# A change to a kernel

A Trainium2 kernel in raw Bass. Each change is traced through the code before it is run; then its result is given, and at the end why.

## The inputs

From the reference program:

~~~python
kernel_name = 'mk_cond_seq_d1_seqx_r4_0b3fc7'
_drawn_inputs = setup_inputs
def setup_inputs(seed: int=0):
    np.random.seed(seed)
    _w = jnp.asarray
    def _rec_inputs():
        import jax
        import jax.numpy as jnp
        _rk = jax.random.key(seed)
        x = -0.0003929 + 0.9999 * jax.random.normal(jax.random.fold_in(_rk, 1), (128, 64, 256), jnp.float32)
        _lenS = 64 - jax.random.randint(jax.random.fold_in(_rk, 7), (128,), 0, max(1, 64 // 4) + 1, jnp.int32)
        _lenS2 = 64 - jax.random.randint(jax.random.fold_in(_rk, 8), (128,), 0, max(1, 64 // 4) + 1, jnp.int32)
        cond_256 = -0.0209273 + 1.04763 * jax.random.normal(jax.random.fold_in(_rk, 11), (128, 64), jnp.float32)
        return (x, cond_256)
    x, cond_256 = _rec_inputs()
    def _L0_cond_setup():
        import jax, jax.numpy as jnp
        import numpy as np
        EPS = 1e-06
        def act_quant(x):
            scale = 127.0 / jnp.clip(jnp.max(jnp.abs(x), axis=-1, keepdims=True), 1e-05, None)
            return jnp.clip(jnp.round(x * scale), -128.0, 127.0) / scale
        def weight_quant(w):
            scale = 1.0 / jnp.clip(jnp.mean(jnp.abs(w)), 1e-05, None)
            return jnp.clip(jnp.round(w * scale), -1.0, 1.0) / scale
        key = jax.random.key(seed)
        k0, k1, k2, k3, k4 = jax.random.split(key, 5)
        B, S, D, FF, C = (4, 1024, 256, 1024, 64)
        return {'x': jax.random.normal(k0, (B, S, D), jnp.float32), 'cond': jax.random.normal(k1, (B, C), jnp.float32), 'norm_w': jax.random.normal(k2, (D, C), jnp.float32) * 0.02, 'up_w': jax.random.normal(k3, (2 * FF, D), jnp.float32) * 0.02, 'down_w': jax.random.normal(k4, (D, FF), jnp.float32) * 0.02}
    _L0_cond_all = _L0_cond_setup()
    _L0_cond_in = {k: v for k, v in _L0_cond_all.items() if k in ('norm_w', 'up_w', 'down_w')}
    del _L0_cond_all
    return {'x': x, 'cond_256': cond_256, 'L0_cond_norm_w': _L0_cond_in['norm_w'], 'L0_cond_up_w': _L0_cond_in['up_w'], 'L0_cond_down_w': _L0_cond_in['down_w']}
def setup_inputs(seed=0):
    import zlib
    import numpy as np
    out = dict(_drawn_inputs(seed))
    spreads = {}
    factors = {'cond_256': 8.0, 'L0_cond_norm_w': 8.0}
    for name, (base, spread) in spreads.items():
        noise = np.random.default_rng([zlib.crc32(name.encode()), seed]).standard_normal(out[name].shape)
        drawn = base * np.exp(spread * noise) if base else spread * noise
        out[name] = jnp.asarray(drawn.astype(out[name].dtype))
    for name, factor in factors.items():
        out[name] = (out[name] * factor).astype(out[name].dtype)
    return out
~~~

## The kernel

This version passes the check below. Parts that the changes do not touch are left out, as marked.

~~~python
import concourse.bass as bass
from concourse import mybir
from contextlib import ExitStack
def cond_bitlinear_ffn(nc: bass.Bass, x, cond_norm, up_wT, down_wT, out):
    fp32, fp16, bf16 = mybir.dt.float32, mybir.dt.float16, mybir.dt.bfloat16
    int16, int32 = mybir.dt.int16, mybir.dt.int32
    ALU, ACT, AX = mybir.AluOpType, mybir.ActivationFunctionType, mybir.AxisListType
    P = 128
    B, S, D = x.shape
    C = cond_norm.shape[0]
    FF = down_wT.shape[0]
    KD = D // P
    NF = FF // P
    NG = 4
    TOK = NG * P
    NT = B * S // TOK
    G = NT * NG
    BT = TOK // S
    SP_B = P // BT
    CW = 512
    NJ = FF // CW
    VAL, GATE = 0, 1
    AHEAD = 2
    F32G = 2
    XS, HS, QS, US, HA = 6, 3, 6, 3, 4
    DEQ = 16
    EPS = 1e-6
    QMIN = 1e-5
    TINY = 1e-30
    TOP = 2.0 ** 10
    EXP_BITS = 0x7F800000
    x_tiles = x.rearrange("b s d -> (b s) d").rearrange("(t p n) d -> t p (n d)", p=P, n=NG)
    out_tiles = out.rearrange("b s d -> (b s) d").rearrange("(t p n) d -> t p (n d)", p=P, n=NG)
    def quantised(g):
        return max(0, min(G, g - (2 if g < 12 else 1 if g < 20 else 0)))
    def downed(g):
        behind = 5 if g < 16 else 4 if g < 24 else 3 if g < G else 0
        return max(0, min(G, g - behind))
    def hcount(g):
        return g + 1 - F32G
    scale_dram = nc.dram_tensor("scale_dram", [B, D], fp32).ap()
    ctx = ExitStack()
    with ctx:
        def sb(name, shape, dt):
            return ctx.enter_context(nc.sbuf_tensor(name, shape, dt))
        def pb(name, shape, dt=fp32):
            return ctx.enter_context(nc.psum_tensor(name, shape, dt))
        def sem(name):
            return ctx.enter_context(nc.semaphore(name))
        ident = sb("ident", [P, P], fp32)
# ... lines 51 to 55 left out
        cn_sb = sb("cn_sb", [C, B + D], fp32)
        cond_sb, norm_sb = cn_sb[:, 0:B], cn_sb[:, B:B + D]
        scaleT = sb("scaleT", [P, KD, BT], fp32)
        hT32 = sb("hT32", [P, F32G, KD, P], fp32)
        cond_rep = sb("cond_rep", [C, BT, SP_B], fp32)
        scale_nat = sb("scale_nat", [P, D], fp32)
        scale_tok = sb("scale_tok", [P, 2, D], fp32)
        maxima = sb("maxima", [P, 1 + 2 * NJ], fp32)
        top = sb("top", [4, NJ], fp32)
        top_low = sb("top_low", [4, NJ], fp32)
        top_pow = sb("top_pow", [4, NJ], fp32)
        top_diag = sb("top_diag", [4, NJ, 4], fp32)
        power = sb("power", [P, 1 + 2 * NJ], fp32)
        recip = sb("recip", [P, 1 + 2 * NJ], fp32)
        comp = sb("comp", [P, NJ, 2], fp32)
        w_in = sb("w_in", [P, NJ, 2, KD, CW], fp32)
        w_hi = sb("w_hi", [P, NJ, 2, KD, CW], fp16)
        w_lo = sb("w_lo", [P, NJ, 2, KD, CW], fp16)
        dw = sb("dw", [P, NF, D], fp32)
        dw_abs = sb("dw_abs", [P, NF, D], bf16)
        dw_int = sb("dw_int", [P, NF, D], int16)
        dw_q = sb("dw_q", [P, NF, D], bf16)
        dsum = sb("dsum", [P, 1], fp32)
# ... lines 79 to 81 left out
        x_sb = sb("x_sb", [P, XS, NG, D], fp32)
# ... lines 83 to 85 left out
        rms = sb("rms", [P, 2, NG], fp32)
        rms_s = sb("rms_s", [P, 2, NG], fp32)
# ... lines 88 to 102 left out
        ps_gate = [pb(f"ps_gate{i}", [P, CW]) for i in range(US)]
        ps_val = [pb(f"ps_val{i}", [P, CW]) for i in range(US)]
        ps_y = [pb(f"ps_y{i}", [P, CW]) for i in range(2)]
        ps_awake, ps_scaleT, ps_rep = ps_gate[2], ps_val[2], ps_val[2]
        ps_xT, ps_nat, ps_chain = ps_y[0], ps_y[1], ps_y[1]
        cond_loaded = sem("cond_loaded")
        w_loaded = [[sem(f"w_loaded{j}{s}") for s in range(2)] for j in range(NJ)]
        dw_loaded = sem("dw_loaded")
        x_first = [sem(f"x_first{i}") for i in range(F32G)]
        x_loaded = [sem(f"x_loaded{i}") for i in range(XS)]
        scale_stored = sem("scale_stored")
        scale_loaded = [sem(f"scale_loaded{i}") for i in range(2)]
        hT_loaded = [sem(f"hT_loaded{i}") for i in range(HS)]
        qT_loaded = [sem(f"qT_loaded{i}") for i in range(QS)]
        y_stored = [sem(f"y_stored{i}") for i in range(2)]
        const_ready = sem("const_ready")
        rms_step = sem("rms_step")
        rms_ready = sem("rms_ready")
        lo_ready = sem("lo_ready")
        y_summed = sem("y_summed")
        setup_step = sem("setup_step")
        rep_ready = sem("rep_ready")
        scaleT_ready = sem("scaleT_ready")
        hT32_ready = sem("hT32_ready")
        scale_ready = sem("scale_ready")
        scale0_ready = sem("scale0_ready")
        wmax_ready = sem("wmax_ready")
        top_ready = sem("top_ready")
        recip_ready = sem("recip_ready")
        comp_ready = sem("comp_ready")
        wlo_ready = sem("wlo_ready")
        drec_ready = sem("drec_ready")
        dw_ready = sem("dw_ready")
        rms_s_ready = sem("rms_s_ready")
        hmul_ready = sem("hmul_ready")
        h_ready = sem("h_ready")
# ... lines 139 to 163 left out
        row_ready = sem("row_ready")
        spread_ready = sem("spread_ready")
        dtotal_ready = sem("dtotal_ready")
        gate_ready = sem("gate_ready")
        val_ready = sem("val_ready")
        y_ready = sem("y_ready")
        block = ctx.enter_context(nc.Block())
        @block.sync
        def _(sp):
            def load_w(j, s):
                sp.dma_start(w_in[:, j, s, :, :], up_wT[:, j, s, :, :]).then_inc(w_loaded[j][s], 16)
            def load_x(t):
                if t >= XS:
                    sp.wait_ge(y_summed, NG * (t - XS + 1))
                sp.dma_start(x_sb[:, t % XS, :, :].rearrange("p n d -> p (n d)"), x_tiles[t, :, :])\
                    .then_inc(x_loaded[t % XS], 16)
            def load_scale(t):
                if t == 1:
                    sp.wait_ge(scale_stored, 16)
                if t >= 2:
                    sp.wait_ge(hmul_ready, hcount(NG * (t - 1) - 1))
                rows = scale_dram[BT * t:BT * (t + 1), :].unsqueeze(1).broadcast_to([BT, SP_B, D])
                sp.dma_start(scale_tok[:, t % 2, :], rows).then_inc(scale_loaded[t % 2], 16)
            def turn_h(g):
                i = g - F32G
                sp.wait_ge(lo_ready, hcount(g))
                if i >= HS:
                    sp.wait_ge(val_ready, NJ * (g - HS + 1))
                sp.dma_start_transpose(out=hT[:, i % HS, :, :, :].rearrange("p s k t -> p (s k) t"),
                                       in_=h_hl[:, g % 2, :, :].rearrange("p s d -> p (s d)"))\
                    .then_inc(hT_loaded[i % HS], 16)
            def turn_q(g):
                sp.wait_ge(q_ready, g + 1)
                if g >= QS:
                    sp.wait_ge(y_ready, g - QS + 1)
                sp.dma_start_transpose(out=qT[:, g % QS, :, :], in_=q_bf[:, g % 2, :])\
                    .then_inc(qT_loaded[g % QS], 16)
            def store(t):
                sp.wait_ge(y_summed, NG * (t + 1))
                sp.dma_start(out_tiles[t, :, :], y_out[:, t % 2, :, :].rearrange("p n d -> p (n d)"))\
                    .then_inc(y_stored[t % 2], 16)
            sp.dma_start(cn_sb[:, :], cond_norm).then_inc(cond_loaded, 16)
            load_w(0, GATE)
            load_w(0, VAL)
            sp.dma_start(x_sb[:, 0, F32G:NG, :].rearrange("p n d -> p (n d)"), x_tiles[0, :, F32G * D:NG * D])\
                .then_inc(x_loaded[0], 16)
            load_w(1, GATE)
            load_w(1, VAL)
            load_x(1)
            sp.wait_ge(scale_ready, 1)
            sp.dma_start(scale_dram, scale_nat[:, :]).then_inc(scale_stored, 16)
            turn_h(2)
            load_scale(1)
            turn_h(3)
            sp.dma_start(dw[:, :, :], down_wT.rearrange("(f p) d -> p f d", p=P)).then_inc(dw_loaded, 16)
            load_x(2)
            for g in range(F32G, G + 2):
# ... lines 221 to 244 left out
        def _(pool):
            def rms_of(t, lo=0, hi=NG):
                i = t + 1 if t or lo else 0
                pool.wait_ge(msq_ready, i + 1)
                nc.gpsimd.tensor_tensor(msq_eps[:, t % 2, lo:hi], msq[:, t % 2, lo:hi], eps[:, lo:hi], ALU.add)\
                    .then_inc(rms_step, 1)
                pool.wait_ge(rms_step, i + 1)
                if t >= 2:
                    pool.wait_ge(rms_s_ready, t - 1)
                if t == 2:
                    pool.wait_ge(h_ready, NJ * F32G)
                nc.gpsimd.tensor_tensor(rms[:, t % 2, lo:hi], msq_eps[:, t % 2, lo:hi], half_neg[:, lo:hi], ALU.pow)\
                    .then_inc(rms_ready, 1)
            def low_part(g):
                pool.wait_ge(hi_ready, hcount(g))
                nc.gpsimd.tensor_tensor(h_hl[:, g % 2, 1, :], h[:, g % 2, :], h_hl[:, g % 2, 0, :], ALU.subtract)\
                    .then_inc(lo_ready, 1)
            def sum_y(g):
                t, n = g // NG, g % NG
                if n == 0 and t >= 2:
                    pool.wait_ge(y_stored[t % 2], 16 * (t // 2))
                pool.wait_ge(y_scaled, g + 1)
                nc.gpsimd.tensor_tensor(y_out[:, t % 2, n, :], y_sc[:, g % 2, :], x_sb[:, t % XS, n, :], ALU.add)\
                    .then_inc(y_summed, 1)
            nc.gpsimd.memset(half_neg[:, :], -0.5).then_inc(const_ready, 1)
            nc.gpsimd.memset(eps[:, :], EPS).then_inc(const_ready, 1)
            nc.gpsimd.memset(ident[:, :], 0.0).then_inc(const_ready, 1)
            nc.gpsimd.memset(ones[:, :], 1.0).then_inc(const_ready, 1)
            pool.wait_ge(const_ready, 4)
            nc.gpsimd.affine_select(out=ident[:, :], in_=ident[:, :], compare_op=ALU.not_equal, fill=1.0,
                                    base=0, pattern=[[-1, P]], channel_multiplier=1).then_inc(const_ready, 1)
            nc.gpsimd.memset(tmax_last[:, :], QMIN).then_inc(identb_ready, 1)
            pool.wait_ge(const_ready, 5)
            nc.gpsimd.tensor_copy(ident_bf[:, :], ident[:, :]).then_inc(identb_ready, 1)
            rms_of(0, 0, F32G)
            rms_of(0, F32G, NG)
            low_part(2)
            low_part(3)
            rms_of(1)
            for g in range(F32G, G + 2):
                if g + AHEAD < G:
                    low_part(g + AHEAD)
                for i in range(downed(g - 2), min(downed(g - 1), G - 1)):
                    sum_y(i)
                if g % NG == 1 and g // NG + 1 < NT:
                    rms_of(g // NG + 1)
        @block.scalar
        def _(act):
            def square(t, n):
                if t == 0 and n < F32G:
                    act.wait_ge(x_first[n], 16)
                elif n == 0 or (t == 0 and n == F32G):
                    act.wait_ge(x_loaded[t % XS], 16 * (t // XS + 1))
                if n == 0 and t >= 2:
                    act.wait_ge(rms_ready, t)
                return nc.scalar.activation(squares_out[:, t % 2, n, :], x_sb[:, t % XS, n, :], ACT.Square,
                                            scale=D ** -0.5, accum_out=msq[:, t % 2, n:n + 1])
            def high_part(g):
                i = g - F32G
                act.wait_ge(hmul_ready, hcount(g))
                if i >= 2:
                    act.wait_ge(hT_loaded[(i - 2) % HS], 16 * ((i - 2) // HS + 1))
                nc.scalar.copy(h_hl[:, g % 2, 0, :], h[:, g % 2, :]).then_inc(hi_ready, 1)
            def w_high(j):
                act.wait_ge(recip_ready, 1 + j)
                for s in (GATE, VAL):
                    col = 1 + 2 * j + s
                    nc.scalar.activation(w_hi[:, j, s, :, :], w_in[:, j, s, :, :], ACT.Copy,
                                         scale=recip[:, col:col + 1]).then_inc(whi_ready, 1)
            def gelu(u):
                g, j = u // NJ, u % NJ
                if g < F32G:
                    act.wait_ge(rms_ready, 1)
                    scale = rms[:, 0, g:g + 1]
                else:
                    scale = comp[:, j, GATE:GATE + 1]
                if g == F32G:
                    act.wait_ge(comp_ready, j + 1)
                if u >= US:
                    act.wait_ge(h_ready, u - US + 1)
                act.wait_ge(gate_ready, u + 1)
                nc.scalar.activation(gel[:, u % US, :], ps_gate[u % US][:, :], ACT.Gelu, scale=scale)\
                    .then_inc(gelu_ready, 1)
            def last_take():
                act.wait_ge(last_turned[0], 1)
                nc.scalar.copy(qT[:, (G - 1) % QS, 0:NF // NJ, :].rearrange("p f t -> p (f t)"),
                               ps_gate[2][:, :].bitcast(bf16)[:, 0:CW]).then_inc(last_qT[0], 1)
            def scale_y(g):
                if g >= 2:
                    act.wait_ge(y_summed, g - 1)
                act.wait_ge(deq_ready, g + 1)
                act.wait_ge(y_ready, g + 1)
                nc.scalar.activation(y_sc[:, g % 2, :], ps_y[g % 2][:, 0:D], ACT.Copy,
                                     scale=deq[:, g % DEQ:g % DEQ + 1]).then_inc(y_scaled, 1)
            for n in range(F32G):
                nc.scalar.dma_start(x_sb[:, 0, n, :], x_tiles[0, :, n * D:(n + 1) * D]).then_inc(x_first[n], 16)
            act.wait_ge(const_ready, 1)
            nc.scalar.activation(table[:, :], half_neg[:, 0:1], ACT.Gelu).then_inc(table_ready, 1)
            square(0, 0)
            square(0, 1).then_inc(msq_ready, 1)
            square(0, 2)
            square(0, 3).then_inc(msq_ready, 1)
            gelu(0)
            gelu(1)
            w_high(0)
            high_part(2)
            square(1, 0)
            square(1, 1)
            gelu(2)
            high_part(3)
            square(1, 2)
            square(1, 3).then_inc(msq_ready, 1)
            w_high(1)
            for g in range(F32G, G + 2):
                if g <= G:
                    gelu(NJ * g - 1)
                if g + AHEAD < G:
                    high_part(g + AHEAD)
                for i in range(downed(g - 2), min(downed(g - 1), G - 1)):
# ... lines 364 to 366 left out
                if g == 3:
                    act.wait_ge(dw_loaded, 16)
                    nc.scalar.activation(dw_abs[:, :, :], dw[:, :, :], ACT.Abs, accum_out=dsum[:, :])\
                        .then_inc(dsum_ready, 1)
                if g == 5:
                    act.wait_ge(drec_ready, 1)
                    nc.scalar.activation(dw_int[:, :, :], dw[:, :, :], ACT.Copy, scale=drec[:, 0:1])\
                        .then_inc(dwint_ready, 1)
# ... lines 375 to 383 left out
        def _(dve):
            count = [0]
            def chain(ins):
                count[0] += 1
                ins.then_inc(setup_step, 1)
                dve.wait_ge(setup_step, count[0])
            def power_of_two(i, lo, hi):
                n = hi - lo
                dve.wait_ge(row_ready, i + 1)
                chain(nc.vector.tensor_reduce(top[0:n, i:i + 1], ps_chain[0:n, 0:P], AX.X, ALU.max))
                chain(nc.vector.tensor_scalar(top_low[0:n, i:i + 1], top[0:n, i:i + 1], TINY, 1.0 / TOP, ALU.max, ALU.mult))
                chain(nc.vector.tensor_scalar(top_pow[0:n, i:i + 1].bitcast(int32), top_low[0:n, i:i + 1].bitcast(int32),
                                              EXP_BITS, None, ALU.bitwise_and))
                nc.vector.tensor_scalar(top_diag[0:n, i, 0:n], ident[0:n, 0:n], top_pow[0:n, i:i + 1], None, ALU.mult)\
                    .then_inc(top_ready, 1)
            def take_power(i, lo, hi):
                dve.wait_ge(spread_ready, i + 1)
                nc.vector.reciprocal(recip[:, lo:hi], ps_chain[:, P:P + hi - lo]).then_inc(recip_ready, 1)
                chain(nc.vector.tensor_copy(power[:, lo:hi], ps_chain[:, P:P + hi - lo]))
            def weight_comp(j):
                lo = 1 + 2 * j
                nc.vector.tensor_scalar(comp[:, j, :], power[:, lo:lo + 2], power[:, 0:1], None, ALU.mult)\
                    .then_inc(comp_ready, 1)
            def first_scale():
                dve.wait_ge(scaleT_summed, 1)
                nc.vector.tensor_scalar(scaleT[:, :, :].rearrange("p k b -> p (k b)"), ps_scaleT[:, 0:KD * BT], 1.0, None,
                                        ALU.add).then_inc(scaleT_ready, 1)
                dve.wait_ge(scaleT_ready, 1)
            def take_xT(g):
                dve.wait_ge(xT_turned, g + 1)
                nc.vector.tensor_tensor(hT32[:, g, :, :].rearrange("p k (b s) -> p (k b) s", s=SP_B),
                                        ps_xT[:, 0:D].rearrange("p (c s) -> p c s", s=SP_B),
                                        scaleT[:, :, :].rearrange("p k b -> p (k b)").unsqueeze(2)
                                        .broadcast_to([P, KD * BT, SP_B]), ALU.mult).then_inc(hT32_ready, 1)
            def scale_max():
                dve.wait_ge(nat_summed, 1)
                nc.vector.tensor_scalar(scale_nat[:, :], ps_nat[:, 0:D], 1.0, None, ALU.add).then_inc(scale_ready, 1)
                dve.wait_ge(scale_ready, 1)
                nc.vector.tensor_reduce(maxima[:, 0:1], scale_nat[:, :], AX.X, ALU.max, apply_absolute_value=True)\
                    .then_inc(wmax_ready, 1)
            def scale_first_tile():
                dve.wait_ge(rep_summed, 1)
                nc.vector.tensor_scalar(scale_tok[:, 0, :], ps_rep[:, 0:D], 1.0, None, ALU.add)\
                    .then_inc(scale0_ready, 1)
            def weight_max(j, s):
                col = 1 + 2 * j + s
                dve.wait_ge(w_loaded[j][s], 16)
                nc.vector.tensor_reduce(maxima[:, col:col + 1], w_in[:, j, s, :, :], AX.XY, ALU.max,
                                        apply_absolute_value=True).then_inc(wmax_ready, 1)
            def weight_low(j, s):
                col = 1 + 2 * j + s
                dve.wait_ge(whi_ready, 2 * j + (1 if s == GATE else 2))
                nc.vector.scalar_tensor_tensor(w_lo[:, j, s, :, :], w_in[:, j, s, :, :], recip[:, col:col + 1],
                                               w_hi[:, j, s, :, :], ALU.mult, ALU.subtract).then_inc(wlo_ready, 1)
            def scale_rms(t):
                dve.wait_ge(rms_ready, t + 2)
                nc.vector.tensor_scalar(rms_s[:, t % 2, :], rms[:, t % 2, :], recip[:, 0:1], None, ALU.mult)\
                    .then_inc(rms_s_ready, 1)
            def scale_h(g):
                t, n = g // NG, g % NG
                if n == 0 or g == F32G:
                    dve.wait_ge(rms_s_ready, t + 1)
                    dve.wait_ge(x_loaded[t % XS], 16 * (t // XS + 1))
                    if t == 0:
                        dve.wait_ge(scale0_ready, 1)
                    else:
                        dve.wait_ge(scale_loaded[t % 2], 16 * ((t + 1) // 2 if t % 2 else t // 2))
                if hcount(g) > 2:
                    dve.wait_ge(lo_ready, hcount(g) - 2)
                nc.vector.scalar_tensor_tensor(h[:, g % 2, :], x_sb[:, t % XS, n, :], rms_s[:, t % 2, n:n + 1],
                                               scale_tok[:, t % 2, :], ALU.mult, ALU.mult).then_inc(hmul_ready, 1)
            def combine(u):
                g, j = u // NJ, u % NJ
                if g < F32G:
                    dve.wait_ge(rms_ready, 1)
                    scale = rms[:, 0, g:g + 1]
                else:
                    scale = comp[:, j, VAL:VAL + 1]
                if g == F32G:
                    dve.wait_ge(comp_ready, j + 1)
                dve.wait_ge(gelu_ready, u + 1)
                dve.wait_ge(val_ready, u + 1)
                nc.vector.scalar_tensor_tensor(act_h[:, g % HA, j, :], ps_val[u % US][:, :], scale, gel[:, u % US, :],
                                               ALU.mult, ALU.mult).then_inc(h_ready, 1)
            def token_scale(g):
                i = g % 2
                dve.wait_ge(h_ready, NJ * (g + 1))
                nc.vector.tensor_reduce(tmax[:, i:i + 1], act_h[:, g % HA, :, :], AX.XY, ALU.max,
                                        apply_absolute_value=True).then_inc(tmax_ready, 1)
                dve.wait_ge(tmax_ready, g + 1)
                nc.vector.tensor_scalar(tclip[:, i:i + 1], tmax[:, i:i + 1], QMIN, None, ALU.max)\
                    .then_inc(tclip_ready, 1)
                dve.wait_ge(tclip_ready, g + 1)
                nc.vector.reciprocal(trec[:, i:i + 1], tclip[:, i:i + 1]).then_inc(trec_ready, 1)
            def dequant_scale(g):
                if g >= DEQ:
                    dve.wait_ge(y_scaled, g - DEQ + 1)
                nc.vector.tensor_scalar(deq[:, g % DEQ:g % DEQ + 1], tclip[:, g % 2:g % 2 + 1], dmean127[:, 0:1], None,
                                        ALU.mult).then_inc(deq_ready, 1)
            def quantise(g):
                i = g % 2
                dve.wait_ge(trec_ready, g + 1)
                nc.vector.tensor_scalar(q_int[:, i, :], act_h[:, g % HA, :, :].rearrange("p j c -> p (j c)"),
                                        trec[:, i:i + 1], 127.0, ALU.mult, ALU.mult).then_inc(qint_ready, 1)
                if g >= 2:
                    dve.wait_ge(qT_loaded[(g - 2) % QS], 16 * ((g - 2) // QS + 1))
                dve.wait_ge(qint_ready, g + 1)
                nc.vector.tensor_copy(q_bf[:, i, :], q_int[:, i, :]).then_inc(q_ready, 1)
            def last_part(lo, hi, i):
                u = NJ * G - 1
                dve.wait_ge(gelu_ready, u + 1)
                dve.wait_ge(last_half, i + 1)
                nc.vector.scalar_tensor_tensor(act_h[:, (G - 1) % HA, NJ - 1, lo:hi], ps_val[(u + i) % US][:, 0:hi - lo],
                                               comp[:, NJ - 1, VAL:VAL + 1], gel[:, u % US, lo:hi], ALU.mult, ALU.mult)\
                    .then_inc(last_h, 1)
                dve.wait_ge(last_h, i + 1)
                nc.vector.tensor_reduce(tmax_last[:, 1 + i:2 + i], act_h[:, (G - 1) % HA, NJ - 1, lo:hi], AX.X, ALU.max,
                                        apply_absolute_value=True).then_inc(last_max, 1)
            def last_group():
                g, i = G - 1, (G - 1) % 2
                dve.wait_ge(identb_ready, 1)
                dve.wait_ge(h_ready, NJ * G - 1)
                nc.vector.tensor_reduce(tmax_last[:, 0:1], act_h[:, g % HA, 0, :], AX.X, ALU.max,
                                        apply_absolute_value=True).then_inc(last_max, 1)
                last_part(0, CW // 2, 0)
                last_part(CW // 2, CW, 1)
                dve.wait_ge(last_max, 3)
                nc.vector.tensor_reduce(tclip[:, i:i + 1], tmax_last[:, :], AX.X, ALU.max).then_inc(tclip_ready, 1)
                dve.wait_ge(tclip_ready, g + 1)
                nc.vector.reciprocal(trec[:, i:i + 1], tclip[:, i:i + 1]).then_inc(trec_ready, 1)
                quantise(g)
                dequant_scale(g)
                dve.wait_ge(last_turned[1], 1)
                nc.vector.tensor_copy(qT[:, g % QS, NF // NJ:NF, :].rearrange("p f t -> p (f t)"),
                                      ps_gate[0][:, :].bitcast(bf16)[:, 0:CW]).then_inc(last_qT[1], 1)
                dve.wait_ge(deq_ready, g + 1)
                dve.wait_ge(y_ready, g + 1)
                nc.vector.scalar_tensor_tensor(y_out[:, (NT - 1) % 2, NG - 1, :], ps_y[g % 2][:, 0:D],
                                               deq[:, g % DEQ:g % DEQ + 1], x_sb[:, (NT - 1) % XS, NG - 1, :],
                                               ALU.mult, ALU.add).then_inc(last_y, 1)
            def down_weight_mean():
                dve.wait_ge(dtotal_ready, 1)
                chain(nc.vector.tensor_scalar(dmean[:, :], ps_y[1][:, 0:1], 1.0 / (D * FF), QMIN, ALU.mult, ALU.max))
                nc.vector.reciprocal(drec[:, :], dmean[:, :]).then_inc(drec_ready, 1)
                chain(nc.vector.tensor_scalar(dmean127[:, :], dmean[:, :], 1.0 / 127.0, None, ALU.mult))
            def ternary_down_weights():
                dve.wait_ge(dwint_ready, 1)
                nc.vector.tensor_scalar(dw_q[:, :, :], dw_int[:, :, :], 1.0, -1.0, ALU.min, ALU.max)\
                    .then_inc(dw_ready, 1)
            dve.wait_ge(cond_loaded, 16)
            nc.vector.tensor_copy(cond_rep[:, :, :], cond_sb[:, 0:BT].unsqueeze(2).broadcast_to([C, BT, SP_B]))\
                .then_inc(rep_ready, 1)
            dve.wait_ge(const_ready, 5)
            first_scale()
            take_xT(0)
            scale_max()
            weight_max(0, GATE)
            weight_max(0, VAL)
            take_xT(1)
            scale_first_tile()
            power_of_two(0, 0, 3)
            weight_max(1, GATE)
            take_power(0, 0, 3)
            dve.wait_ge(recip_ready, 1)
            scale_rms(0)
            weight_max(1, VAL)
            scale_h(2)
            weight_comp(0)
            combine(0)
            power_of_two(1, 3, 5)
            scale_h(3)
            weight_low(0, GATE)
            take_power(1, 3, 5)
            weight_low(0, VAL)
            weight_comp(1)
            combine(1)
            dve.wait_ge(recip_ready, 2)
            weight_low(1, GATE)
            combine(2)
            weight_low(1, VAL)
            for g in range(F32G, G):
                if g + AHEAD < G:
                    if (g + AHEAD) % NG == 0:
                        scale_rms((g + AHEAD) // NG)
                    scale_h(g + AHEAD)
                combine(NJ * g - 1)
# ... lines 570 to 577 left out
                combine(NJ * g)
                if g == 5:
                    ternary_down_weights()
            last_group()
        @block.tensor
        def _(pe):
            def keep_awake(n):
                for _ in range(n):
                    nc.tensor.transpose(ps_awake[:, 0:P], ident[:, :], ident[:, :])
            def first_scale():
                for k in range(KD):
                    ins = nc.tensor.matmul(ps_scaleT[:, k * BT:(k + 1) * BT], norm_sb[:, k * P:(k + 1) * P],
                                           cond_sb[:, 0:BT], start=True, stop=True)
                ins.then_inc(scaleT_summed, 1)
            def turn_x(g):
                pe.wait_ge(x_first[g], 16)
                if g >= 1:
                    pe.wait_ge(hT32_ready, g)
                for k in range(KD):
                    ins = nc.tensor.transpose(ps_xT[:, k * P:(k + 1) * P], x_sb[:, 0, g, k * P:(k + 1) * P], ident[:, :])
                ins.then_inc(xT_turned, 1)
            def rows(i, lo, hi, ready):
                pe.wait_ge(wmax_ready, ready)
                if i >= 1:
                    pe.wait_ge(recip_ready, i)
                nc.tensor.transpose(ps_chain[0:hi - lo, 0:P], maxima[:, lo:hi], ident[:, :]).then_inc(row_ready, 1)
            def spread(i, lo, hi):
                pe.wait_ge(top_ready, i + 1)
                n = hi - lo
                nc.tensor.matmul(ps_chain[:, P:P + n], ones[0:n, :], top_diag[0:n, i, 0:n], start=True, stop=True)\
                    .then_inc(spread_ready, 1)
            def project_f32(bank, g, j, s):
                for k in range(KD):
                    ins = nc.tensor.matmul(bank[:, :], hT32[:, g, k, :], w_in[:, j, s, k, :], start=(k == 0),
                                           stop=(k == KD - 1))
                return ins
            def project(bank, g, j, s):
                hs = hT[:, (g - F32G) % HS, :, :, :]
                for k in range(KD):
                    nc.tensor.matmul(bank[:, :], hs[:, 0, k, :], w_hi[:, j, s, k, :], start=(k == 0), stop=False)
                    if g == F32G and k == 0:
                        pe.wait_ge(wlo_ready, 2 * j + (1 if s == GATE else 2))
                    nc.tensor.matmul(bank[:, :], hs[:, 0, k, :], w_lo[:, j, s, k, :], start=False, stop=False)
                for k in range(KD):
                    ins = nc.tensor.matmul(bank[:, :], hs[:, 1, k, :], w_hi[:, j, s, k, :], start=False,
                                           stop=(k == KD - 1))
                return ins
            def half(u, s):
                g, j = u // NJ, u % NJ
                if u >= US:
                    if s == GATE:
                        pe.wait_ge(gelu_ready, u - US + 1)
                    else:
                        pe.wait_ge(h_ready, u - US + 1)
                if g < F32G:
                    if g == 0:
                        pe.wait_ge(w_loaded[j][s], 16)
                    if j == 0 and s == GATE:
                        pe.wait_ge(hT32_ready, g + 1)
                else:
                    if g == F32G:
                        pe.wait_ge(whi_ready, 2 * j + (1 if s == GATE else 2))
                    if j == 0 and s == GATE:
                        pe.wait_ge(hT_loaded[(g - F32G) % HS], 16 * ((g - F32G) // HS + 1))
                into = project_f32 if g < F32G else project
                if s == GATE:
                    into(ps_gate[u % US], g, j, s).then_inc(gate_ready, 1)
                else:
                    into(ps_val[u % US], g, j, s).then_inc(val_ready, 1)
            def last_val():
                g, j, u = G - 1, NJ - 1, NJ * G - 1
                hs = hT[:, (g - F32G) % HS, :, :, :]
                for i in range(2):
                    lo, hi = i * CW // 2, (i + 1) * CW // 2
                    pe.wait_ge(h_ready, u - US + 1 + i)
                    bank = ps_val[(u + i) % US]
                    parts = [(hs[:, p, k, :], w, k) for p, w in ((0, w_hi), (0, w_lo), (1, w_hi)) for k in range(KD)]
                    for m, (left, w, k) in enumerate(parts):
                        ins = nc.tensor.matmul(bank[:, 0:CW // 2], left, w[:, j, VAL, k, lo:hi], start=(m == 0),
                                               stop=(m == len(parts) - 1))
                    ins.then_inc(last_half, 1)
            def last_turn():
                pe.wait_ge(identb_ready, 2)
                pe.wait_ge(gelu_ready, NJ * G)
                pe.wait_ge(q_ready, G)
                for j in range(NJ):
                    bank = (ps_gate[2], ps_gate[0])[j][:, :].bitcast(bf16)
                    for f in range(NF // NJ):
                        c = j * CW + f * P
                        ins = nc.tensor.transpose(bank[:, f * P:(f + 1) * P], q_bf[:, (G - 1) % 2, c:c + P], ident_bf[:, :])
                    ins.then_inc(last_turned[j], 1)
            def last_down():
                g = G - 1
                pe.wait_ge(y_scaled, g - 1)
                for f in range(NF):
                    if f % (NF // NJ) == 0:
                        pe.wait_ge(last_qT[f // (NF // NJ)], 1)
                    ins = nc.tensor.matmul(ps_y[g % 2][:, 0:D], qT[:, g % QS, f, :], dw_q[:, f, :], start=(f == 0),
                                           stop=(f == NF - 1))
                ins.then_inc(y_ready, 1)
            def down(g):
                if g == 0:
                    pe.wait_ge(dw_ready, 1)
                if g >= 2:
                    pe.wait_ge(y_scaled, g - 1)
                pe.wait_ge(qT_loaded[g % QS], 16 * (g // QS + 1))
                for f in range(NF):
                    ins = nc.tensor.matmul(ps_y[g % 2][:, 0:D], qT[:, g % QS, f, :], dw_q[:, f, :], start=(f == 0),
                                           stop=(f == NF - 1))
                ins.then_inc(y_ready, 1)
            pe.wait_ge(const_ready, 5)
            keep_awake(6)
            pe.wait_ge(cond_loaded, 16)
            first_scale()
            turn_x(0)
            nc.tensor.matmul(ps_nat[:, 0:D], cond_sb, norm_sb, start=True, stop=True).then_inc(nat_summed, 1)
            half(0, GATE)
            turn_x(1)
            pe.wait_ge(rep_ready, 1)
            pe.wait_ge(scaleT_ready, 1)
            nc.tensor.matmul(ps_rep[:, 0:D], cond_rep[:, :, :].rearrange("c b s -> c (b s)"), norm_sb,
                             start=True, stop=True).then_inc(rep_summed, 1)
            half(0, VAL)
            pe.wait_ge(scale_ready, 1)
            rows(0, 0, 3, 3)
            half(1, GATE)
            spread(0, 0, 3)
            half(1, VAL)
            half(2, GATE)
            rows(1, 3, 5, 5)
            pe.wait_ge(scale0_ready, 1)
            half(2, VAL)
            spread(1, 3, 5)
            half(3, GATE)
            half(3, VAL)
            for g in range(F32G, G + 1):
                if g < G:
                    for u in range(NJ * g, NJ * (g + 1)):
                        half(u, GATE)
# ... lines 717 to 720 left out
                if g == 3:
                    pe.wait_ge(dsum_ready, 1)
                    nc.tensor.matmul(ps_y[1][:, 0:1], ones[:, :], dsum[:, :], start=True, stop=True)\
                        .then_inc(dtotal_ready, 1)
# ... lines 725 to 729 left out
def chunks_first(up_w):
    ff, k = 512, 128
    w = up_w.reshape(2, up_w.shape[0] // (2 * ff), ff, up_w.shape[1] // k, k)
    return w.transpose(4, 1, 0, 3, 2).copy()
def kernel(x, cond_256, L0_cond_norm_w, L0_cond_up_w, L0_cond_down_w):
# ... lines 735 to 745 left out
    args = [nc.dram_tensor(name, a.shape, _mybir.dt.from_np(a.dtype), kind="ExternalInput").ap()
            for name, a in laid_out.items()]
    out = nc.dram_tensor("out", laid_out["x"].shape, _mybir.dt.float32, kind="ExternalOutput").ap()
# ... lines 749 to 752 left out
~~~

## The check

Each version is built for the chip and then run in the instruction-level simulator with its race detector on. The run must end, and the outputs must be finite and agree with the reference within bounds. A version can fail by a data race, a semaphore race, a deadlock, NaN or inf, wrong values, a read of memory that it has not written, or a refusal by the build. The simulator fills memory that was never written with NaN and refuses most reads of bytes that still belong to an earlier tile. The race detector takes semaphore waits and drains, with what follows from them, as order. Queue order serves between TensorE's matmuls and transposes, except in the row-tile case below; on another engine it does not order a compute instruction's write after an earlier compute instruction's read, whatever the distance. It also counts as data races, when nothing orders them, two engines on one PSUM bank and 32-partition quadrant, reads included; two matmuls from different row tiles of one tiling mode into one bank and quadrant; and two Pool instructions in which different Q7 cores both read or both write the same 16 partitions, the cores being counted from each operand's start partition. A wait on an engine's compute instruction covers its earlier compute instructions. Most reads of SBUF or PSUM bytes last written under another tensor's name are refused, padding included.

## Change 1, to the kernel above

~~~diff
--- before.py
+++ after.py
@@ -27,7 +27,7 @@
     EPS = 1e-6
     QMIN = 1e-5
     TINY = 1e-30
-    TOP = 2.0 ** 10
+    TOP, H_ROOM = 2.0 ** 14, 2.0 ** -4
     EXP_BITS = 0x7F800000
     x_tiles = x.rearrange("b s d -> (b s) d").rearrange("(t p n) d -> t p (n d)", p=P, n=NG)
     out_tiles = out.rearrange("b s d -> (b s) d").rearrange("(t p n) d -> t p (n d)", p=P, n=NG)
@@ -60,7 +60,7 @@
         cond_rep = sb("cond_rep", [C, BT, SP_B], fp32)
         scale_nat = sb("scale_nat", [P, D], fp32)
         scale_tok = sb("scale_tok", [P, 2, D], fp32)
-        maxima = sb("maxima", [P, 1 + 2 * NJ], fp32)
+        bounds = sb("bounds", [P, 1 + 2 * NJ], fp32)
         top = sb("top", [4, NJ], fp32)
         top_low = sb("top_low", [4, NJ], fp32)
         top_pow = sb("top_pow", [4, NJ], fp32)
@@ -69,6 +69,8 @@
         recip = sb("recip", [P, 1 + 2 * NJ], fp32)
         comp = sb("comp", [P, NJ, 2], fp32)
         w_in = sb("w_in", [P, NJ, 2, KD, CW], fp32)
+        w_abs = sb("w_abs", [P, 2, KD, CW], bf16)
+        warm = sb("warm", [P, CW], bf16)
         w_hi = sb("w_hi", [P, NJ, 2, KD, CW], fp16)
         w_lo = sb("w_lo", [P, NJ, 2, KD, CW], fp16)
         dw = sb("dw", [P, NF, D], fp32)
@@ -107,6 +109,7 @@
         ps_xT, ps_nat, ps_chain = ps_y[0], ps_y[1], ps_y[1]
         cond_loaded = sem("cond_loaded")
         w_loaded = [[sem(f"w_loaded{j}{s}") for s in range(2)] for j in range(NJ)]
+        w_first = [sem(f"w_first{k}") for k in range(KD)]
         dw_loaded = sem("dw_loaded")
         x_first = [sem(f"x_first{i}") for i in range(F32G)]
         x_loaded = [sem(f"x_loaded{i}") for i in range(XS)]
@@ -122,6 +125,8 @@
         y_summed = sem("y_summed")
         setup_step = sem("setup_step")
         rep_ready = sem("rep_ready")
+        warm_ready = sem("warm_ready")
+        wsum_ready = sem("wsum_ready")
         scaleT_ready = sem("scaleT_ready")
         hT32_ready = sem("hT32_ready")
         scale_ready = sem("scale_ready")
@@ -170,6 +175,8 @@
         block = ctx.enter_context(nc.Block())
         @block.sync
         def _(sp):
+            def load_first(n):
+                sp.dma_start(x_sb[:, 0, n, :], x_tiles[0, :, n * D:(n + 1) * D]).then_inc(x_first[n], 16)
             def load_w(j, s):
                 sp.dma_start(w_in[:, j, s, :, :], up_wT[:, j, s, :, :]).then_inc(w_loaded[j][s], 16)
             def load_x(t):
@@ -202,8 +209,10 @@
                 sp.wait_ge(y_summed, NG * (t + 1))
                 sp.dma_start(out_tiles[t, :, :], y_out[:, t % 2, :, :].rearrange("p n d -> p (n d)"))\
                     .then_inc(y_stored[t % 2], 16)
-            sp.dma_start(cn_sb[:, :], cond_norm).then_inc(cond_loaded, 16)
-            load_w(0, GATE)
+            load_first(0)
+            for k in range(KD):
+                sp.dma_start(w_in[:, 0, GATE, k, :], up_wT[:, 0, GATE, k, :]).then_inc(w_first[k], 16)
+            load_first(1)
             load_w(0, VAL)
             sp.dma_start(x_sb[:, 0, F32G:NG, :].rearrange("p n d -> p (n d)"), x_tiles[0, :, F32G * D:NG * D])\
                 .then_inc(x_loaded[0], 16)
@@ -305,6 +314,11 @@
                 if i >= 2:
                     act.wait_ge(hT_loaded[(i - 2) % HS], 16 * ((i - 2) // HS + 1))
                 nc.scalar.copy(h_hl[:, g % 2, 0, :], h[:, g % 2, :]).then_inc(hi_ready, 1)
+            def weight_sum(j, s):
+                col = 1 + 2 * j + s
+                act.wait_ge(w_loaded[j][s], 16)
+                nc.scalar.activation(w_abs[:, s, :, :], w_in[:, j, s, :, :], ACT.Abs, accum_out=bounds[:, col:col + 1])\
+                    .then_inc(wsum_ready, 1)
             def w_high(j):
                 act.wait_ge(recip_ready, 1 + j)
                 for s in (GATE, VAL):
@@ -336,8 +350,7 @@
                 act.wait_ge(y_ready, g + 1)
                 nc.scalar.activation(y_sc[:, g % 2, :], ps_y[g % 2][:, 0:D], ACT.Copy,
                                      scale=deq[:, g % DEQ:g % DEQ + 1]).then_inc(y_scaled, 1)
-            for n in range(F32G):
-                nc.scalar.dma_start(x_sb[:, 0, n, :], x_tiles[0, :, n * D:(n + 1) * D]).then_inc(x_first[n], 16)
+            nc.scalar.dma_start(cn_sb[:, :], cond_norm).then_inc(cond_loaded, 16)
             act.wait_ge(const_ready, 1)
             nc.scalar.activation(table[:, :], half_neg[:, 0:1], ACT.Gelu).then_inc(table_ready, 1)
             square(0, 0)
@@ -345,16 +358,18 @@
             square(0, 2)
             square(0, 3).then_inc(msq_ready, 1)
             gelu(0)
+            weight_sum(1, GATE)
+            w_high(0)
+            weight_sum(1, VAL)
             gelu(1)
-            w_high(0)
             high_part(2)
             square(1, 0)
             square(1, 1)
+            w_high(1)
             gelu(2)
-            high_part(3)
             square(1, 2)
             square(1, 3).then_inc(msq_ready, 1)
-            w_high(1)
+            high_part(3)
             for g in range(F32G, G + 2):
                 if g <= G:
                     gelu(NJ * g - 1)
@@ -402,7 +417,7 @@
                 chain(nc.vector.tensor_copy(power[:, lo:hi], ps_chain[:, P:P + hi - lo]))
             def weight_comp(j):
                 lo = 1 + 2 * j
-                nc.vector.tensor_scalar(comp[:, j, :], power[:, lo:lo + 2], power[:, 0:1], None, ALU.mult)\
+                nc.vector.tensor_scalar(comp[:, j, :], power[:, lo:lo + 2], power[:, 0:1], 1.0 / H_ROOM, ALU.mult, ALU.mult)\
                     .then_inc(comp_ready, 1)
             def first_scale():
                 dve.wait_ge(scaleT_summed, 1)
@@ -419,7 +434,7 @@
                 dve.wait_ge(nat_summed, 1)
                 nc.vector.tensor_scalar(scale_nat[:, :], ps_nat[:, 0:D], 1.0, None, ALU.add).then_inc(scale_ready, 1)
                 dve.wait_ge(scale_ready, 1)
-                nc.vector.tensor_reduce(maxima[:, 0:1], scale_nat[:, :], AX.X, ALU.max, apply_absolute_value=True)\
+                nc.vector.tensor_reduce(bounds[:, 0:1], scale_nat[:, :], AX.X, ALU.max, apply_absolute_value=True)\
                     .then_inc(wmax_ready, 1)
             def scale_first_tile():
                 dve.wait_ge(rep_summed, 1)
@@ -427,8 +442,12 @@
                     .then_inc(scale0_ready, 1)
             def weight_max(j, s):
                 col = 1 + 2 * j + s
-                dve.wait_ge(w_loaded[j][s], 16)
-                nc.vector.tensor_reduce(maxima[:, col:col + 1], w_in[:, j, s, :, :], AX.XY, ALU.max,
+                if (j, s) == (0, GATE):
+                    for k in range(KD):
+                        dve.wait_ge(w_first[k], 16)
+                else:
+                    dve.wait_ge(w_loaded[j][s], 16)
+                nc.vector.tensor_reduce(bounds[:, col:col + 1], w_in[:, j, s, :, :], AX.XY, ALU.max,
                                         apply_absolute_value=True).then_inc(wmax_ready, 1)
             def weight_low(j, s):
                 col = 1 + 2 * j + s
@@ -437,7 +456,7 @@
                                                w_hi[:, j, s, :, :], ALU.mult, ALU.subtract).then_inc(wlo_ready, 1)
             def scale_rms(t):
                 dve.wait_ge(rms_ready, t + 2)
-                nc.vector.tensor_scalar(rms_s[:, t % 2, :], rms[:, t % 2, :], recip[:, 0:1], None, ALU.mult)\
+                nc.vector.tensor_scalar(rms_s[:, t % 2, :], rms[:, t % 2, :], recip[:, 0:1], H_ROOM, ALU.mult, ALU.mult)\
                     .then_inc(rms_s_ready, 1)
             def scale_h(g):
                 t, n = g // NG, g % NG
@@ -530,37 +549,36 @@
                 dve.wait_ge(dwint_ready, 1)
                 nc.vector.tensor_scalar(dw_q[:, :, :], dw_int[:, :, :], 1.0, -1.0, ALU.min, ALU.max)\
                     .then_inc(dw_ready, 1)
+            nc.vector.memset(warm[:, :], 1.0).then_inc(warm_ready, 1)
+            dve.wait_ge(const_ready, 5)
+            first_scale()
+            take_xT(0)
             dve.wait_ge(cond_loaded, 16)
             nc.vector.tensor_copy(cond_rep[:, :, :], cond_sb[:, 0:BT].unsqueeze(2).broadcast_to([C, BT, SP_B]))\
                 .then_inc(rep_ready, 1)
-            dve.wait_ge(const_ready, 5)
-            first_scale()
-            take_xT(0)
+            weight_max(0, GATE)
             scale_max()
-            weight_max(0, GATE)
             weight_max(0, VAL)
+            power_of_two(0, 0, 3)
+            take_power(0, 0, 3)
             take_xT(1)
             scale_first_tile()
-            power_of_two(0, 0, 3)
-            weight_max(1, GATE)
-            take_power(0, 0, 3)
             dve.wait_ge(recip_ready, 1)
             scale_rms(0)
-            weight_max(1, VAL)
             scale_h(2)
             weight_comp(0)
             combine(0)
+            weight_low(0, GATE)
             power_of_two(1, 3, 5)
+            weight_low(0, VAL)
+            take_power(1, 3, 5)
+            weight_comp(1)
             scale_h(3)
-            weight_low(0, GATE)
-            take_power(1, 3, 5)
-            weight_low(0, VAL)
-            weight_comp(1)
             combine(1)
             dve.wait_ge(recip_ready, 2)
             weight_low(1, GATE)
+            weight_low(1, VAL)
             combine(2)
-            weight_low(1, VAL)
             for g in range(F32G, G):
                 if g + AHEAD < G:
                     if (g + AHEAD) % NG == 0:
@@ -581,9 +599,9 @@
             last_group()
         @block.tensor
         def _(pe):
-            def keep_awake(n):
+            def keep_awake(n, cols):
                 for _ in range(n):
-                    nc.tensor.transpose(ps_awake[:, 0:P], ident[:, :], ident[:, :])
+                    nc.tensor.matmul(ps_awake[:, 0:cols], warm[:, 0:P], warm[:, 0:cols], start=True, stop=True)
             def first_scale():
                 for k in range(KD):
                     ins = nc.tensor.matmul(ps_scaleT[:, k * BT:(k + 1) * BT], norm_sb[:, k * P:(k + 1) * P],
@@ -596,22 +614,29 @@
                 for k in range(KD):
                     ins = nc.tensor.transpose(ps_xT[:, k * P:(k + 1) * P], x_sb[:, 0, g, k * P:(k + 1) * P], ident[:, :])
                 ins.then_inc(xT_turned, 1)
-            def rows(i, lo, hi, ready):
-                pe.wait_ge(wmax_ready, ready)
-                if i >= 1:
+            def rows(i, lo, hi):
+                if i == 0:
+                    pe.wait_ge(wmax_ready, 3)
+                    pe.wait_ge(scale_ready, 1)
+                else:
+                    pe.wait_ge(wsum_ready, 2)
                     pe.wait_ge(recip_ready, i)
-                nc.tensor.transpose(ps_chain[0:hi - lo, 0:P], maxima[:, lo:hi], ident[:, :]).then_inc(row_ready, 1)
+                nc.tensor.transpose(ps_chain[0:hi - lo, 0:P], bounds[:, lo:hi], ident[:, :]).then_inc(row_ready, 1)
             def spread(i, lo, hi):
                 pe.wait_ge(top_ready, i + 1)
                 n = hi - lo
                 nc.tensor.matmul(ps_chain[:, P:P + n], ones[0:n, :], top_diag[0:n, i, 0:n], start=True, stop=True)\
                     .then_inc(spread_ready, 1)
-            def project_f32(bank, g, j, s):
+            def project_f32(bank, g, j, s, between):
                 for k in range(KD):
+                    if k == 1 and between:
+                        between()
+                    if (g, j, s) == (0, 0, GATE):
+                        pe.wait_ge(w_first[k], 16)
                     ins = nc.tensor.matmul(bank[:, :], hT32[:, g, k, :], w_in[:, j, s, k, :], start=(k == 0),
                                            stop=(k == KD - 1))
                 return ins
-            def project(bank, g, j, s):
+            def project(bank, g, j, s, between):
                 hs = hT[:, (g - F32G) % HS, :, :, :]
                 for k in range(KD):
                     nc.tensor.matmul(bank[:, :], hs[:, 0, k, :], w_hi[:, j, s, k, :], start=(k == 0), stop=False)
@@ -622,7 +647,7 @@
                     ins = nc.tensor.matmul(bank[:, :], hs[:, 1, k, :], w_hi[:, j, s, k, :], start=False,
                                            stop=(k == KD - 1))
                 return ins
-            def half(u, s):
+            def half(u, s, between=None):
                 g, j = u // NJ, u % NJ
                 if u >= US:
                     if s == GATE:
@@ -630,7 +655,7 @@
                     else:
                         pe.wait_ge(h_ready, u - US + 1)
                 if g < F32G:
-                    if g == 0:
+                    if g == 0 and (j, s) != (0, GATE):
                         pe.wait_ge(w_loaded[j][s], 16)
                     if j == 0 and s == GATE:
                         pe.wait_ge(hT32_ready, g + 1)
@@ -641,9 +666,9 @@
                         pe.wait_ge(hT_loaded[(g - F32G) % HS], 16 * ((g - F32G) // HS + 1))
                 into = project_f32 if g < F32G else project
                 if s == GATE:
-                    into(ps_gate[u % US], g, j, s).then_inc(gate_ready, 1)
+                    into(ps_gate[u % US], g, j, s, between).then_inc(gate_ready, 1)
                 else:
-                    into(ps_val[u % US], g, j, s).then_inc(val_ready, 1)
+                    into(ps_val[u % US], g, j, s, between).then_inc(val_ready, 1)
             def last_val():
                 g, j, u = G - 1, NJ - 1, NJ * G - 1
                 hs = hT[:, (g - F32G) % HS, :, :, :]
@@ -685,29 +710,26 @@
                     ins = nc.tensor.matmul(ps_y[g % 2][:, 0:D], qT[:, g % QS, f, :], dw_q[:, f, :], start=(f == 0),
                                            stop=(f == NF - 1))
                 ins.then_inc(y_ready, 1)
+            pe.wait_ge(warm_ready, 1)
+            keep_awake(5, CW)
             pe.wait_ge(const_ready, 5)
-            keep_awake(6)
+            turn_x(0)
             pe.wait_ge(cond_loaded, 16)
             first_scale()
-            turn_x(0)
             nc.tensor.matmul(ps_nat[:, 0:D], cond_sb, norm_sb, start=True, stop=True).then_inc(nat_summed, 1)
             half(0, GATE)
+            half(0, VAL, lambda: rows(0, 0, 3))
+            spread(0, 0, 3)
             turn_x(1)
             pe.wait_ge(rep_ready, 1)
             pe.wait_ge(scaleT_ready, 1)
             nc.tensor.matmul(ps_rep[:, 0:D], cond_rep[:, :, :].rearrange("c b s -> c (b s)"), norm_sb,
                              start=True, stop=True).then_inc(rep_summed, 1)
-            half(0, VAL)
-            pe.wait_ge(scale_ready, 1)
-            rows(0, 0, 3, 3)
             half(1, GATE)
-            spread(0, 0, 3)
-            half(1, VAL)
-            half(2, GATE)
-            rows(1, 3, 5, 5)
+            half(1, VAL, lambda: rows(1, 3, 5))
+            half(2, GATE, lambda: spread(1, 3, 5))
             pe.wait_ge(scale0_ready, 1)
             half(2, VAL)
-            spread(1, 3, 5)
             half(3, GATE)
             half(3, VAL)
             for g in range(F32G, G + 1):
~~~

### Trace

1. Hunks, in order.
- `TOP` goes from 2^10 to 2^14, and `H_ROOM` = 2^-4 is new.
- `maxima` becomes `bounds`. New SBUF: `w_abs` (4 KiB per partition) and `warm` (1 KiB). New semaphores: `w_first[k]`, `warm_ready`, `wsum_ready`.
- SP: x groups 0 and 1 move here, weight (0,GATE) is split into two DMAs on `w_first`, and `cn_sb` moves to the ACT queue.
- ACT: new `weight_sum(1,s)` into `bounds` columns 3 and 4; `w_high`, `high_part` and `gelu` are reordered.
- DVE: `weight_comp` and `scale_rms` take `H_ROOM`; `weight_max(0,GATE)` waits on `w_first`; both `weight_max(1,·)` calls leave; the setup is reordered.
- PE: `keep_awake` uses `warm`; `rows` has new waits; `between` callbacks are added; the setup is reordered. Banks: `ps_y[0]` (xT), `ps_y[1]` (nat, chain), `ps_val[2]` (scaleT, rep), `ps_gate[2]` (awake).

2. Scaling. Does fp16 overflow? `top_pow` is the power of two at or below max/2^14, so weights scaled by the maximum stay below 2^15 = 32768, under 65504. For j = 1 the bound is a sum of magnitudes over 1024 elements, which is never less than the maximum, so those values are smaller. With weights near 0.02 the sum is near 16, and typical scaled weights are tens, with low parts near 0.02; the pair stays precise. For h, the scale reaches below 2^15 · 2^-4 = 2^11, and a normalised x near 6 gives about 12000. `comp` multiplies by 1/`H_ROOM` = 16, which undoes the factor. Values hold.

3. Loads. `w_loaded[0][GATE]` is never incremented now. Who waits on it? `weight_max` takes the `w_first` branch for (0,GATE); `half` has `if g == 0 and (j, s) != (0, GATE)`; `weight_sum` runs only for j = 1. `project_f32` waits `w_first[k]` before each k of half(0,GATE). `w_high(0)` on ACT waits `recip_ready` 1, which follows DVE's waits on both `w_first`. Every reader of that block is ordered, and no wait is orphaned. `cn_sb` still increments `cond_loaded` once by 16, and its PE and DVE readers wait for 16 or follow a result that does.

4. Warm matmuls. The DVE memset fills all of `warm`, and PE waits `warm_ready` 1. The output is 512 fp32 columns, one bank, `ps_gate[2]`. The next writer there is half(2,GATE) on PE, and TensorE matmuls complete in program order, as the Trainium skill's TensorE page states. `turn_x(0)` comes after `const_ready` 5, so `ident` is complete. Legal and ordered.

5. Progress. Can the reordered setup lock up?
- PE: turn_x(0), first_scale, nat, half(0,GATE) on `hT32_ready` 1, then half(0,VAL) with rows(0) on `wmax_ready` 3.
- DVE reaches 3 through weight_max(0,GATE), scale_max and weight_max(0,VAL), none of which needs a later PE instruction. DVE then takes `row_ready` 1; PE spread(0) takes `top_ready` 1; take_power(0) takes `spread_ready` 1.
- PE turn_x(1) and rep feed take_xT(1) and scale_first_tile. scale_rms(0) needs `rms_ready` 2, from ACT's first four squares.
- ACT: gelu(0), weight_sum(1,GATE), w_high(0) on `recip_ready` 1, weight_sum(1,VAL). `wsum_ready` becomes 2 and rows(1) goes ahead. DVE combine(0) needs gelu(0) and `val_ready` 1.
- spread(1) sits inside half(2,GATE) and needs `top_ready` 2, after combine(0) and weight_low(0,GATE), both reachable. w_high(1) then gets `recip_ready` 2. half(3,GATE) needs `gelu_ready` 1, half(3,VAL) `h_ready` 1.
No cycle.

6. `between` inside an open group. rows(0) writes `ps_y[1]` while half(0,VAL) accumulates in `ps_val[0]`; rows(1) does so while `ps_val[1]` is open; spread(1) while `ps_gate[2]` is open. The banks differ, so no zero region is cleared under a partial sum.

7. rows(0) against DVE in `ps_y[1]`. scale_max reads `ps_nat` there. rows(0) waits `scale_ready` 1, which that read increments. Closed. spread(0) waits `top_ready` 1, after the DVE read of row 0 through `chain`. Closed.

8. rows(1) against DVE in `ps_y[1]`. take_power(0) has two reads of `ps_chain[:, P:P + 3]`: the reciprocal, `.then_inc(recip_ready, 1)`, and afterwards `chain(nc.vector.tensor_copy(power[:, lo:hi], ps_chain[:, P:P + hi - lo]))`, which increments `setup_step`. rows(1) is a transpose into `ps_chain[0:2, 0:128]`: same bank, quadrant 0. Does anything order it after the copy?
- `pe.wait_ge(recip_ready, i)` with i = 1 is met by the reciprocal, the instruction before the copy, so it does not cover the copy.
- `pe.wait_ge(wsum_ready, 2)` is met by ACT. Before it ACT waited on `recip_ready` 1 in w_high(0), gelu(0)'s `rms_ready` and `gate_ready`, and loads. None lies after the copy.
- Earlier PE waits: turn_x(1) has `hT32_ready` 1 (take_xT(0), before the copy); rep has `rep_ready` and `scaleT_ready`, both before; half(1,·) has only weight loads, since u < US and j = 1. `scale0_ready`, which does follow the copy, is waited on only after rows(1).
- `hT32_ready` 2 is first required in half(2,GATE), also after rows(1).
Before the change `rows(1, 3, 5, 5)` waited `wmax_ready` 5, whose last increment, weight_max(1,VAL), came after take_power(0) on DVE and covered the copy. Removing both weight_max(1,·) calls removed that order.

9. What the pair amounts to. The columns are disjoint (0:128 against 128:131), but a PE write and a VectorE read of one bank and quadrant collide all the same, as the Trainium skill's PSUM page says. In time the copy would usually end well before rows(1), because a weight sum and several matmuls lie between; the detector accepts only waits and drains, with what follows from them, as order here, and none covers it.

10. Remaining places. rows(1) reads `bounds` columns 3 and 4, complete at `wsum_ready` 2. spread(1) waits `top_ready` 2, after the copy in DVE order. half(2,VAL) waits `scale0_ready` before overwriting `ps_val[2]`. weight_comp(1) follows the chained second copy. The two `w_abs` slots are distinct and unread. high_part(3) needs `hmul_ready` 2, from scale_h(3) before combine(1). No further fault appears in the printed lines; the left-out ones lie outside this path.

11. Weighing. The one fault is DVE's `power` copy out of `ps_chain` against rows(1) in the same bank and quadrant, with no wait chain on any schedule. The forecast is a data race report, a PSUM bank conflict; without the detector the numbers would probably be right.

Verdict before the run: it fails with a data race (chance of passing: 10 in 100).

### Result

The version failed with a data race.

~~~text
PsumBankConflict: PSUM bank conflict (core 0): PE WRITE(ps_y1) and the earlier DVE READ(ps_y1) both use PSUM bank 7, partitions 0-31, and nothing orders them: the earlier instruction is DVE instruction #14 and engine PE is only synchronized with DVE instructions through #13.
Prior Instruction I-1852 : DVE TensorCopy out=[dt.float32@power_set:[[5, 128], [1, 3]]] in=[dt.float32@ps_y1_set+128:[[512, 128], [1, 3]]]  update:S[setup_step]++1
Current Instruction I-3352 :  PE Matmult wait:S[recip_ready]>=1 out=[dt.float32@ps_y1_set:[[512, 2], [1, 128]]] in=[dt.float32@ident_set:[[128, 128], [1, 128]], dt.float32@bounds_set+3:[[5, 128], [1, 2]]] start_tensor_calc=True stop_tensor_calc=True is_transpose=True tile_size=(128, 32) tile_position=(0, 0)  update:S[row_ready]++1
~~~

## Trying a fix

Step 8 found it: DVE #14, I-1852, is the `power` copy from `ps_y1`; PE's I-3352 is `rows(1, 3, 5)`, whose `recip_ready` 1 covers only #13, the reciprocal. Swapping these reads makes the existing wait cover both, without a new semaphore.

~~~diff
--- before.py
+++ after.py
@@ -414,6 +414,6 @@
             def take_power(i, lo, hi):
                 dve.wait_ge(spread_ready, i + 1)
+                chain(nc.vector.tensor_copy(power[:, lo:hi], ps_chain[:, P:P + hi - lo]))
                 nc.vector.reciprocal(recip[:, lo:hi], ps_chain[:, P:P + hi - lo]).then_inc(recip_ready, 1)
-                chain(nc.vector.tensor_copy(power[:, lo:hi], ps_chain[:, P:P + hi - lo]))
             def weight_comp(j):
                 lo = 1 + 2 * j
~~~

`recip_ready` 1 now follows both reads of the bank, so `rows(1, 3, 5)` cannot overlap either. Counts and space stay the same, and the copy needs only `spread_ready`, so no cycle arises. DVE still waits `recip_ready` before reading `recip`, and `weight_comp` reads a chained `power`. The remaining risk is a fault that the first report hid, in the reordered setup or in left-out lines. Chance of passing: 88 in 100.

The patched version passed the check.

The pass confirms that an existing wait now covers both reads; the patched version was not run on a chip. The patch cures the fault and keeps the whole change. It orders slightly more than needed: the reciprocal waits for the chained copy, so `w_high(0)` and `w_high(1)` on ACT start after it too. No other printed place needs the same mend.

## Why change 1 failed

The rule, in the message and on the Trainium skill's PSUM page, is that two engines in one bank and quadrant need order, disjoint columns included. Before the change `wmax_ready` 5 gave it. On a chip nothing orders the pair either, and an overlap raises `PSUM_COLLISION`. But ACT's `w_high(0)` and `weight_sum(1, VAL)` lie between, so an actual overlap looks unlikely; not run.

The trace in hindsight. Step 8 decided it: it named the copy, the short `recip_ready` wait and the lost `wmax_ready` 5. One false aside: step 2 says "low parts near 0.02". With the bound near 17, `top_pow` is 2^-10, so a weight of 0.02 scales to about 20; fp16 spacing there is 2^-6, so the low part is at most 2^-7, about 0.008. The conclusion stands. The patched version keeps the scaling, the split loads, the reordering and the callbacks inside open groups, so its pass settles the doubts of steps 2, 3, 5 and 6 for the simulator. Step 9's guess that the copy usually ends first was not run.

To carry over. When a change moves work to another engine and drops a wait with it, list every earlier read and write that the dropped wait covered. A semaphore incremented by the first of two accesses to a PSUM bank and quadrant does not order another engine's access to them after the second.
